# A change to a kernel

A Trainium2 kernel in Tile. Each change is traced through the code before it is run; then its result is given, and at the end why.

## The inputs

From the reference program:

~~~python
kernel_name = 'mk_decoder_postln_d4_seqx_r8_d5ea24'
~~~

The reference program's inputs, by name, type and shape:

~~~text
x: float32 [32, 64, 128]
ctx_1024: float32 [32, 64, 128]
mask_1x1xSxS2_bk0: bool [1, 1, 64, 64]
mask_Bx1x1xS2_ik0: int32 [32, 1, 1, 64]
mask_1x1xSxS2_ik0: int32 [1, 1, 64, 64]
L0_attn_wq: float32 [128, 128]
L0_attn_bq: float32 [128]
L0_attn_wk: float32 [128, 128]
L0_attn_bk: float32 [128]
L0_attn_wv: float32 [128, 128]
L0_attn_bv: float32 [128]
L0_attn_wo: float32 [128, 128]
L0_attn_bo: float32 [128]
L0_xattn_Wq_c: float32 [128, 128]
L0_xattn_bq_c: float32 [128]
L0_xattn_Wk_s: float32 [128, 128]
L0_xattn_bk_s: float32 [128]
L0_xattn_Wv_s: float32 [128, 128]
L0_xattn_bv_s: float32 [128]
L0_xattn_Wq_s: float32 [128, 128]
L0_xattn_bq_s: float32 [128]
L0_xattn_Wk_c: float32 [128, 128]
L0_xattn_bk_c: float32 [128]
L0_xattn_Wv_c: float32 [128, 128]
L0_xattn_bv_c: float32 [128]
L0_xattn_Wg: float32 [128, 256]
L0_xattn_bg: float32 [128]
L0_ffn_wqkv: float32 [2, 128, 1536]
L0_ffn_q_scale: float32 [2, 64]
L0_ffn_k_scale: float32 [2, 64]
L0_ffn_wo: float32 [2, 512, 128]
L0_ffn_ln_g: float32 [2, 128]
L0_ffn_ln_b: float32 [2, 128]
L0_ffn_w1: float32 [2, 128, 682]
L0_ffn_b1: float32 [2, 682]
L0_ffn_w2: float32 [2, 341, 128]
L0_ffn_b2: float32 [2, 128]
L1_attn_wq: float32 [1024, 128]
L1_attn_w_kv_down: float32 [64, 128]
L1_attn_w_k_up: float32 [1024, 64]
L1_attn_w_v_up: float32 [1024, 64]
L1_attn_wo: float32 [128, 1024]
L1_xattn_Wq: float32 [128, 128]
L1_xattn_Wk: float32 [128, 128]
L1_xattn_Wv: float32 [128, 128]
L1_xattn_Wo: float32 [128, 128]
L1_xattn_bo: float32 [128]
L1_ffn_Wr: float32 [8, 128]
L1_ffn_br: float32 [8]
L1_ffn_W1: float32 [8, 512, 128]
L1_ffn_b1: float32 [8, 512]
L1_ffn_W2: float32 [8, 128, 512]
L1_ffn_b2: float32 [8, 128]
L2_attn_Wq: float32 [128, 128]
L2_attn_bq: float32 [128]
L2_attn_Wk: float32 [128, 128]
L2_attn_bk: float32 [128]
L2_attn_Wv: float32 [128, 128]
L2_attn_bv: float32 [128]
L2_attn_Wo: float32 [128, 128]
L2_attn_bo: float32 [128]
L2_xattn_Wq: float32 [128, 128]
L2_xattn_bq: float32 [128]
L2_xattn_Wk: float32 [128, 128]
L2_xattn_bk: float32 [128]
L2_xattn_Wv: float32 [128, 128]
L2_xattn_bv: float32 [128]
L2_xattn_Wo: float32 [128, 128]
L2_xattn_bo: float32 [128]
L2_ffn_gate_w: float32 [128, 8]
L2_ffn_gate_b: float32 [8]
L2_ffn_w1: float32 [8, 128, 512]
L2_ffn_b1: float32 [8, 512]
L2_ffn_w2: float32 [8, 512, 128]
L2_ffn_b2: float32 [8, 128]
L3_attn_Wq: float32 [128, 128]
L3_attn_bq: float32 [128]
L3_attn_Wk: float32 [128, 128]
L3_attn_bk: float32 [128]
L3_attn_Wv: float32 [128, 128]
L3_attn_bv: float32 [128]
L3_attn_Wo: float32 [128, 128]
L3_attn_bo: float32 [128]
L3_attn_token_positions: int32 [256]
L3_xattn_Wq: float32 [128, 128]
L3_xattn_bq: float32 [128]
L3_xattn_Wk: float32 [128, 128]
L3_xattn_bk: float32 [128]
L3_xattn_Wv: float32 [128, 128]
L3_xattn_bv: float32 [128]
L3_ffn_kernel: bfloat16 [128, 128]
L3_ffn_input_scale: float32 [1]
L3_ffn_kernel_scale: float32 [1]
L3_ffn_bias: bfloat16 [128]
~~~

## The kernel

This version passes the check below. Parts that the changes do not touch are left out, as marked.

~~~python
# ... lines 1 to 5 stand in the diff
from concourse import mybir
from concourse._compat import with_exitstack
F32 = mybir.dt.float32
BF16 = mybir.dt.bfloat16
I32 = mybir.dt.int32
U8 = mybir.dt.uint8
AF = mybir.ActivationFunctionType
ALU = mybir.AluOpType
AX = mybir.AxisListType
P = 128
B, S, D = 32, 64, 128
NT = B * S
NBLK = 4
TB = NT // NBLK
BPB = B // NBLK
TPB = TB // P
CAP = 80
NEXP = 8
HID = 341
HCH = ((0, 128), (128, 128), (256, 85))
MASKED = -float(2.0**66)
EPS = 1e-5
def _constants():
    f = np.float32
    p = np.arange(P)
    c = {}
    c["ident"] = np.eye(P, dtype=f)
# ... lines 33 to 39 stand in the diff
    c["ebase"] = np.broadcast_to(np.arange(8, dtype=f) * f(CAP), (P, 8))
    c["slots"] = np.broadcast_to(np.arange(NEXP * CAP, dtype=f), (P, NEXP * CAP))
    c["slotc"] = np.arange(P, dtype=f)[:, None] + np.arange(8, dtype=f)[None, :] * f(CAP)
    pos = np.arange(S, dtype=f)
    sgn8 = np.where(p % 2 == 0, f(-1), f(1))[:, None]
    th0 = pos[:, None] / np.exp(
        (f(2.0) * np.arange(4, dtype=f) / f(8) * f(math.log(10000.0))).astype(f)
    )
    th3 = pos[:, None] * (f(1.0) / f(10000.0) ** (np.arange(0, 8, 2, dtype=f) / f(8)))
    for name, th in (("r0", th0), ("r3", th3)):
        th = th.astype(f)[:, (p % 8) // 2].T
        cos, sin = np.cos(th), np.sin(th) * sgn8
        s8 = f(1.0 / math.sqrt(8))
        c[name] = np.concatenate([cos * s8, sin * s8, cos, sin], 1)
    d64 = np.arange(64)
    sgn64 = np.where(d64 < 32, f(-1), f(1))[None, :]
    inv = f(1.0) / f(10000.0) ** (np.arange(0, 64, 2, dtype=f) / f(64))
    fr = pos[:, None] * inv[None, :]
    fr = np.concatenate([fr, fr], 1).astype(f)
    cos, sin = np.cos(fr), np.sin(fr) * sgn64
    tab = np.concatenate([cos * f(0.125), sin * f(0.125), cos, sin], 1)
    c["r1"] = np.concatenate([tab, tab], 0)
    half = np.arange(0, 64, 2, dtype=f)
    base = (half + f(0.4 * 64)) / f(1.4 * 64)
    power = (pos - f(S // 2)) / f(32.0)
    sc = base[None, :] ** power[:, None]
# ... lines 66 to 78 stand in the diff
    def add(self, name, a):
        a = np.asarray(a)
        assert a.ndim == 2 and a.shape[0] <= self.rows, (name, a.shape)
        self.at[name] = (self.n, a.shape[1], a.shape[0])
        self.n += a.shape[1]
        self.pieces.append(a)
    def array(self):
        out = np.zeros((self.rows, self.n), np.float32)
        for (o, n, r), a in zip(self.at.values(), self.pieces):
            out[:r, o : o + n] = a
        return out
def _packs(i):
    col = lambda v: np.asarray(v).reshape(-1, 1)
    swap = np.arange(P) ^ 1
    packs = {}
    def pack(name, **pieces):
        packs[name] = pk = _Pack(P)
# ... lines 96 to 102 stand in the diff
    pack("const2", **{n: cst[n] for n in late})
    def attn8(name, pre, names, rope=False, bias=True, out=True):
        wq, wk, wv, wo = (np.asarray(i[pre + n]) for n in names[:3] + (names[3] if out else names[2],))
        pc = dict(wq=wq.T, wk=wk.T, wv=wv.T)
# ... lines 107 to 114 stand in the diff
    low = ("wq", "wk", "wv", "wo", "bq", "bk")
    up = ("Wq", "Wk", "Wv", "Wo", "bq", "bk")
    attn8("l0a", "L0_attn_", low, rope=True)
    attn8("l1x", "L1_xattn_", up, bias=False)
    attn8("l2a", "L2_attn_", up)
    attn8("l2x", "L2_xattn_", up)
    attn8("l3a", "L3_attn_", up, rope=True)
    attn8("l3x", "L3_xattn_", up, out=False)
    w = lambda n: np.asarray(i["L0_xattn_" + n])
    pack(
        "l0x", wqc=w("Wq_c").T, wks=w("Wk_s").T, wvs=w("Wv_s").T, wqs=w("Wq_s").T,
        wkc=w("Wk_c").T, wvc=w("Wv_c").T, wg0=w("Wg")[:, :128].T, wg1=w("Wg")[:, 128:].T,
        bqc=col(w("bq_c")), bks=col(w("bk_s")), bqs=col(w("bq_s")), bkc=col(w("bk_c")),
        bg=col(w("bg")),
        bv=np.concatenate([np.broadcast_to(w("bv_s"), (64, 128)), np.broadcast_to(w("bv_c"), (64, 128))]),
    )
    w = lambda n: np.asarray(i["L0_ffn_" + n])
    for l in range(2):
        pc = dict(wqkv=w("wqkv")[l])
        pc["wo"] = w("wo")[l].reshape(4, 128, 128).transpose(1, 0, 2).reshape(128, 512)
        pc["w1"] = w("w1")[l]
        for j, (o, n) in enumerate(HCH):
            pc[f"w2_{j}"] = w("w2")[l][o : o + n]
            pc[f"b1a_{j}"] = col(w("b1")[l][o : o + n])
            pc[f"b1g_{j}"] = col(w("b1")[l][HID + o : HID + o + n])
        pc.update(g=col(w("ln_g")[l]), b=col(w("ln_b")[l]))
        pack(f"l0f{l}", **pc)
    w = lambda n: np.asarray(i["L1_attn_" + n])
    pack(
        "l1a", wq=w("wq").T, down=w("w_kv_down").T, kup=w("w_k_up").T, vup=w("w_v_up").T,
        wo=w("wo").T.reshape(8, 128, 128).transpose(1, 0, 2).reshape(128, 1024),
    )
    f1 = lambda n: np.asarray(i["L1_ffn_" + n])
    f2 = lambda n: np.asarray(i["L2_ffn_" + n])
    chunked = lambda b: b.reshape(8, 4, 128).transpose(2, 0, 1).reshape(128, 32)
    pack("l1f", wr=f1("Wr").T, b1=chunked(f1("b1")), b2=f1("b2"))
    pack("l2f", wr=f2("gate_w"), b1=chunked(f2("b1")))
    packs["rows"] = rows = _Pack(1)
    row = lambda v: np.asarray(v).reshape(1, -1)
    for n, key in (
        ("l0a_bo", "L0_attn_bo"), ("l1x_bo", "L1_xattn_bo"), ("l2a_bo", "L2_attn_bo"),
        ("l2x_bo", "L2_xattn_bo"), ("l3a_bo", "L3_attn_bo"), ("l0a_bv", "L0_attn_bv"),
        ("l2a_bv", "L2_attn_bv"), ("l2x_bv", "L2_xattn_bv"), ("l3a_bv", "L3_attn_bv"),
        ("l3x_bv", "L3_xattn_bv"), ("l1f_br", "L1_ffn_br"), ("l2f_br", "L2_ffn_gate_b"),
        ("s_in", "L3_ffn_input_scale"), ("s_k", "L3_ffn_kernel_scale"),
    ):
        rows.add(n, row(i[key]))
    w = lambda n: np.asarray(i["L0_ffn_" + n])
    rot = (np.arange(64) + 32) % 64
    for l in range(2):
        rows.add(f"l0f_b2{l}", row(w("b2")[l]))
        qs, ks = w("q_scale")[l], w("k_scale")[l]
        rows.add(f"qk{l}", row(np.concatenate([qs, qs[rot], ks, ks[rot]])))
    return packs
def _host(i):
    packs = _packs(i)
    arrays = {n: pk.array() for n, pk in packs.items()}
# ... lines 172 to 177 stand in the diff
    f1 = lambda n: np.asarray(i["L1_ffn_" + n])
    f2 = lambda n: np.asarray(i["L2_ffn_" + n])
    arrays["l1f_w1"] = f1("W1").transpose(0, 2, 1)
    arrays["l1f_w2"] = f1("W2").transpose(0, 2, 1).reshape(8, 4, 128, 128).transpose(0, 2, 1, 3)
    arrays["l2f_w1"] = f2("w1")
    arrays["l2f_w2"] = f2("w2").reshape(8, 4, 128, 128).transpose(0, 2, 1, 3)
    arrays["l2f_b2"] = f2("b2").reshape(1, NEXP * D)
    arrays["l3f_k"] = np.asarray(i["L3_ffn_kernel"])
    arrays["l3f_b"] = np.asarray(i["L3_ffn_bias"]).reshape(1, D)
    arrays["m1"] = np.asarray(i["mask_1x1xSxS2_bk0"]).reshape(S, S)
    arrays["m3p"] = np.asarray(i["mask_Bx1x1xS2_ik0"]).reshape(1, B * S)
    arrays["m3s"] = np.asarray(i["mask_1x1xSxS2_ik0"]).reshape(S, S)
    return {n: np.ascontiguousarray(a) for n, a in arrays.items()}, at
def bc(ap, axis, n):
    ap = ap.unsqueeze(axis)
    shape = list(ap.shape)
    shape[axis] = n
    return ap.to_broadcast(shape)
class Decoder:
    def __init__(self, ctx, tc, ins, at, out):
# ... lines 198 to 207 stand in the diff
        return self.keep.tile(shape, dt, tag=name, name=name, bufs=bufs)
    def once(self, shape, name, dt=F32):
        return self.sb(shape, name, 1, dt)
    def load(self, tile_, src):
        self.nc.sync.dma_start(tile_, src)
    ROTATING = dict(
        dict.fromkeys(("l0x", "l0f0", "l0f1", "l1a"), ("wbig", 2)),
        **dict.fromkeys(("l0a", "l1x", "l2a", "l2x", "l3a", "l3x"), ("wattn", 3)),
    )
    def load_pack(self, name):
        n = self.ins[name].shape[1]
        tag, bufs = self.ROTATING.get(name, ("w_" + name, 1))
        t = self.keep.tile([P, n], F32, tag=tag, name="w_" + name, bufs=bufs)
        src = self.ins[name]
        if src.shape[0] == 1:
            src = src[0].partition_broadcast(P)
        self.load(t[:, :n], src)
        return {k: t[:r if r > 1 else P, o : o + w] for k, (o, w, r) in self.at[name].items()}
    def mm(self, out, lhsT, rhs, start=True, stop=True):
        self.nc.tensor.matmul(out, lhsT=lhsT, rhs=rhs, start=start, stop=stop)
    def tt(self, out, a, b, op, eng=None):
        (eng or self.nc.vector).tensor_tensor(out=out, in0=a, in1=b, op=op)
    def setup(self):
        nc = self.nc
        self.c = self.load_pack("const0")
        self.xt, self.xT = [], []
        w = {}
        w["l0a"] = self.load_pack("l0a")
        for b in range(NBLK):
            xT = self.const([P, TB], "xT", bufs=6)
            self.load(xT, self.ins["xT"][:, b * TB : (b + 1) * TB])
            x = self.const([P, TPB, D], "x", bufs=6)
            self.load(x, self.ins["x"][:, b * TPB : (b + 1) * TPB, :])
            self.xT.append(xT)
            self.xt.append(x)
            if b == 0:
                self.rows = self.load_pack("rows")
        self.ctxT = []
        w["l0x"] = self.load_pack("l0x")
        for b in range(NBLK):
            c = self.const([P, TB], f"ctxT{b}")
            self.load(c, self.ins["ctxT"][:, b * TB : (b + 1) * TB])
            self.ctxT.append(c)
        self.c.update(self.load_pack("const1"))
# ... lines 252 to 263 stand in the diff
        nc.gpsimd.memset(self.nhalf, -0.5)
        self.v8 = []
        for n in range(2):
            v = self.const([P, BPB, 8, 2, 9], f"v8_{n}")
            nc.gpsimd.memset(v, 0.0)
            nc.gpsimd.memset(v[0:64, :, :, 0, 8:9], 1.0)
            nc.gpsimd.memset(v[64:128, :, :, 1, 8:9], 1.0)
            self.v8.append(v)
    def rstd(self, var, n):
        nc = self.nc
        r = self.sb([P, TPB], "rstd", 4)
        nc.gpsimd.tensor_scalar(r[:, :n], var, EPS, None, ALU.add)
        self.tt(r[:, :n], r[:, :n], self.nhalf[:, :n], ALU.pow, nc.gpsimd)
        return r
    def layernorm(self, z, last=False):
        nc = self.nc
        st = self.sb([P, TPB, 6], "bnst", 3)
        mv = self.sb([P, TPB, 2], "bnmv", 3)
        for t in range(TPB):
            nc.vector.bn_stats(st[:, t, :], z[:, t, :])
            nc.vector.bn_aggr(mv[:, t, :], st[:, t, :])
        r = self.rstd(mv[:, :, 1], TPB)
        x = self.const([P, TPB, D], "x", bufs=6)
        for t in range(TPB):
            nc.vector.tensor_scalar(
                x[:, t, :], z[:, t, :], mv[:, t, 0:1], r[:, t : t + 1], ALU.subtract, ALU.mult
            )
        if last:
            return x, None
        return x, self.transposed(x)
    def transposed(self, x):
        ps = self.ps("M", "xTps")
        for t in range(TPB):
            self.nc.tensor.transpose(ps[:, t * P : (t + 1) * P], x[:, t, :], self.ident)
        xT = self.const([P, TB], "xT", bufs=6)
        self.nc.scalar.copy(xT, ps)
        return xT
    def residual(self, x, row):
# ... lines 302 to 381 stand in the diff
        for j in range(n):
            self.nc.tensor.transpose(ps[:, j * P : (j + 1) * P], flat[:, j * P : (j + 1) * P], self.ident)
# ... lines 384 to 449 stand in the diff
            m = s.shape[1]
            mx = self.sb([P, m], "mx8", 4)
            nc.vector.tensor_reduce(mx, s, AX.X, ALU.max)
            self.tt(d, s, bc(mx, 2, S), ALU.subtract)
        nc.scalar.activation(dst, dst, AF.Exp)
        sm = self.sb([P, n], "rec", 3)
        nc.vector.tensor_reduce(sm, dst, AX.X, ALU.add)
        nc.vector.reciprocal(sm, sm)
        self.tt(dst, dst, bc(sm, 2, S), ALU.mult, nc.gpsimd)
    def gated_xattn(self, name):
        nc = self.nc
        w = self.w[name]
        s = 1.0 / math.sqrt(D)
        hbg = self.once([P, 1], "hbg")
        nc.vector.tensor_scalar(hbg, w["bg"], 0.5, None, ALU.mult)
        new = []
        for blk in range(NBLK):
            xT, cT = self.xT[blk], self.ctxT[blk]
            pr = {}
            for n, src, sc in (("qc", xT, s), ("ks", cT, 1.0), ("qs", cT, s), ("kc", xT, 1.0)):
                ps = self.ps("M", "proj")
                self.mm(ps, w["w" + n], src)
                pr[n] = self.sb([P, TB], "f512", 8)
                nc.vector.tensor_scalar(pr[n], ps, w["b" + n], sc, ALU.add, ALU.mult)
            v = self.sb([P, BPB, D], "f1024", 6)
            for h in range(2):
                ps = self.ps("M", "vps")
                for j in range(4):
                    t = slice((4 * h + j) * S, (4 * h + j + 1) * S)
                    self.mm(ps[0:64, j * D : (j + 1) * D], cT[:, t], w["wvs"])
                    self.mm(ps[64:128, j * D : (j + 1) * D], xT[:, t], w["wvc"])
                self.tt(v[:, 4 * h : 4 * h + 4, :], ps.rearrange("p (b d) -> p b d", d=D), bc(w["bv"], 1, 4), ALU.add)
            ps = self.ps("S", "sx")
            s4 = ps.rearrange("p (n u k) -> p n u k", u=2, k=S)
            for b in range(BPB):
                o, t = slice(64 * (b % 2), 64 * (b % 2) + 64), slice(b * S, (b + 1) * S)
                self.mm(s4[o, b // 2, 0, :], pr["qc"][:, t], pr["ks"][:, t])
                self.mm(s4[o, b // 2, 1, :], pr["qs"][:, t], pr["kc"][:, t])
            p = self.sb([P, 8, S], "p8", 4)
            self.softmax(p, [(p, ps.rearrange("p (h k) -> p h k", k=S))], 8)
            pT = self.probs_T(p, 4)
            cps = [self.ps("O", "c2s"), self.ps("Y", "s2c")]
            for u in range(2):
                g = slice(64 * u, 64 * u + 64)
# ... lines 494 to 496 left out
            c0, c1 = (self.sb([P, TB], "f512", 8) for _ in range(2))
            nc.scalar.copy(c0, cps[0])
            nc.scalar.copy(c1, cps[1])
            gp = self.ps("M", "gate")
            self.mm(gp, w["wg0"], c0, True, False)
            self.mm(gp, w["wg1"], c1, False, True)
            th = self.sb([P, TB], "f512", 8)
# ... lines 504 to 507 left out
            zp = self.ps("M", "zps")
# ... lines 509 to 513 left out
        self.xt, self.xT = [a for a, _ in new], [b for _, b in new]
    def rope64(self, ps, tab, dst, rn=None):
# ... lines 516 to 518 left out
        t1 = self.sb([P, 8, 64], "f512", 8)
        t2 = self.sb([P, 8, 64], "f512", 8)
# ... lines 521 to 531 left out
    def attn64(self, qT, kT, v, nh, wo, y):
        nc = self.nc
        pr = self.sb([P, nh, 2, S], f"p64_{nh}", 2)
        parts = []
        for u in range(2):
            g = slice(64 * u, 64 * u + 64)
            ps = self.ps("S", "s64")[:, : nh * S].rearrange("p (n k) -> p n k", k=S)
# ... lines 539 to 546 left out
        flat = pr.rearrange("p n u k -> p (n u) k")
        for c in range(nh // 4):
            pT = self.probs_T(flat[:, 8 * c : 8 * c + 8, :], 4)
            ops = self.ps("O", "o64").rearrange("p (n q) -> p n q", q=P)
# ... lines 551 to 559 left out
    def local_transformer(self, names):
# ... lines 561 to 567 left out
        new = []
        for l, name in enumerate(names):
            w = self.w[name]
            nxt = []
            for blk in range(NBLK):
                x = cur[blk]
                hp = self.ps("M", "hps")
# ... lines 575 to 577 left out
                hT = self.sb([P, TB], "f512", 8)
                nc.scalar.copy(hT, hp)
                y = self.ps("Y", "y64")
                wv = w["wqkv"][:, 1024:1536].rearrange("p (n u d) -> p n u d", u=2, d=64)
# ... lines 582 to 586 left out
                        ps = self.ps("M", "qkps")
                        self.mm(ps, hT[:, tok], w["wqkv"][:, c * 512 : (c + 1) * 512])
                        sq = self.sb([P, 8, 64], "f512", 8)
# ... lines 590 to 600 left out
                    vp = self.ps("M", "v64").rearrange("p (b n d) -> p b n d", b=2, d=64)
# ... lines 602 to 605 left out
                    v = self.sb([P, 2, 4, 64], "f512", 8)
# ... lines 607 to 610 left out
                sh = self.ps("M", "shps")[:, 0:256].rearrange("p (t d) -> p t d", d=64)
                st = self.sb([P, TPB, 2, 6], "bnst2", 2)
                mv = self.sb([P, TPB, 2], "bnmv", 3)
# ... lines 614 to 620 left out
                hn = self.sb([P, TPB, D], "f512", 8)
# ... lines 622 to 626 left out
                tp = self.ps("M", "hnT")
                for t in range(TPB):
                    nc.tensor.transpose(tp[:, t * P : (t + 1) * P], hn[:, t, :], self.ident)
                hT = self.sb([P, TB], "f512", 8)
                nc.vector.tensor_scalar(hT, tp, w["g"], w["b"], ALU.mult, ALU.add)
                y = self.ps("Y", "y2")
                hs = []
                for j, (o, n) in enumerate(HCH):
                    ap, gp = self.ps("S", "aps"), self.ps("M", "gps")
                    self.mm(gp[:n], w["w1"][:, HID + o : HID + o + n], hT)
                    self.mm(ap[:n], w["w1"][:, o : o + n], hT)
                    ge = self.sb([P, TB], "f512", 8)
# ... lines 639 to 653 left out
        self.xt, self.xT = [a for a, _ in new], [b for _, b in new]
    def latent_attn(self, name):
        nc = self.nc
        w = self.w[name]
        tab = self.c["r1"]
        new = []
        for blk in range(NBLK):
            xT = self.xT[blk]
            lp = self.ps("M", "latps")
# ... lines 663 to 665 left out
            y = self.ps("Y", "y64")
            wv = w["vup"].rearrange("p (n u d) -> p n u d", u=2, d=64)
# ... lines 668 to 673 left out
                        ps = self.ps("M", "qkps")
# ... lines 675 to 680 left out
                    vp = self.ps("M", "v64").rearrange("p (n d) -> p n d", d=64)
# ... lines 682 to 688 left out
        self.xt, self.xT = [a for a, _ in new], [b for _, b in new]
    def route(self, blk, wr, br, oh, gate=None):
        nc = self.nc
        ps = self.ps("M", "rps")[:, 0 : TPB * 8].rearrange("p (t e) -> p t e", e=8)
# ... lines 693 to 695 left out
        mx = self.sb([P, TPB], "rmx", 4)
        self.tt(lg, ps, bc(br, 1, TPB), ALU.add)
        nc.vector.tensor_reduce(mx, lg, AX.X, ALU.max)
        if gate is not None:
# ... lines 700 to 705 left out
            mx = gate
# ... lines 707 to 719 left out
    def dense_experts(self, name):
# ... lines 721 to 723 left out
        for blk in range(NBLK):
            oh = self.sb([P, TPB, 8], "oh", 4)
            self.route(blk, w["wr"], self.rows["l1f_br"], oh)
            tp = self.ps("M", "ohT")
# ... lines 728 to 731 left out
            bp = self.ps("Y", "b2ps")
# ... lines 733 to 738 left out
        new = []
# ... lines 740 to 742 left out
                h = self.sb([P, 4, TB], "f2048", 3)
                for c in range(4):
                    ps = self.ps(("S", "M")[c % 2], "hps")
# ... lines 746 to 755 left out
                tmp = self.sb([P, TPB, D], "f512", 8)
# ... lines 757 to 760 left out
        self.xt, self.xT = [a for a, _ in new], [b for _, b in new]
    def capacity_experts(self, name):
# ... lines 763 to 767 left out
        for blk in range(NBLK):
# ... lines 769 to 773 left out
        inc, tot = self.ps("M", "inc"), self.ps("M", "tot")
# ... lines 775 to 793 left out
        d0, d1 = self.ps("O", "disp0"), self.ps("Y", "disp1")
# ... lines 795 to 803 left out
        b2 = self.once([CAP, NEXP, D], "l2f_b2")
        self.load(b2.rearrange("p e d -> p (e d)"), self.ins["l2f_b2"][0].partition_broadcast(CAP))
        eo = self.once([CAP, NEXP, D], "eo")
        for e in range(NEXP):
            w1, w2 = self.expert_weights(name, e)
            hp = self.ps("S", "hps")[:, 0 : 4 * CAP].rearrange("p (c n) -> p c n", n=CAP)
            for c in range(4):
                self.mm(hp[:, c, :], w1[:, c * P : (c + 1) * P], disp[:, e * CAP : (e + 1) * CAP])
            h = self.sb([P, 4, CAP], "f512", 8)
            self.tt(h, hp, bc(w["b1"][:, 4 * e : 4 * e + 4], 2, CAP), ALU.add)
            nc.scalar.activation(h, h, AF.Gelu_apprx_tanh)
            ep = self.ps("M", "eps")[0:CAP, 0:D]
            for c in range(4):
                self.mm(ep, h[:, c, :], w2[:, c, :], c == 0, c == 3)
            self.tt(eo[:, e, :], ep, b2[:, e, :], ALU.add)
        new = []
        for blk in range(NBLK):
            sp = self.ps("PT", "slotT")
            for t in range(TPB):
                n = blk * TPB + t
                self.mm(sp[0:CAP, t * P : (t + 1) * P], slot[:, n : n + 1].to_broadcast([P, CAP]), self.ident)
            st = self.sb([CAP, TB], "slotT", 2)
            nc.scalar.copy(st, sp[0:CAP, :])
            secT = [self.sb([CAP, 4, TB], "f2048", 3) for _ in range(2)]
            for e in range(NEXP):
                nc.vector.tensor_scalar(
                    secT[e // 4][:, e % 4, :], st, self.c["slotc"][0:CAP, e : e + 1], None, ALU.is_equal
                )
            y = self.ps("Y", "y2")
# ... lines 833 to 836 left out
            for t in range(TPB):
                n = blk * TPB + t
                nc.vector.scalar_tensor_tensor(
                    z[:, t, :], y[:, t * P : (t + 1) * P], gate[:, n : n + 1], self.xt[blk][:, t, :], ALU.mult, ALU.add
                )
            new.append(self.layernorm(z))
        self.xt, self.xT = [a for a, _ in new], [b for _, b in new]
    def masks(self):
        nc = self.nc
        m8 = self.once([P, S], "m1_u8", U8)
        for r in range(2):
            self.load(m8[64 * r : 64 * r + 64, :], self.ins["m1"])
        self.mask1 = self.const([P, S], "mask1", BF16)
        nc.vector.tensor_scalar(self.mask1, m8, 0.0, MASKED, ALU.is_equal, ALU.mult)
        s32 = self.once([P, S], "m3s_i32", I32)
        for r in range(2):
# ... lines 853 to 863 stand in the diff
        nc = self.nc
        p = self.sb([P, 4], "sparts", 2)
        nc.vector.reciprocal(p[:, 0:1], s)
        nc.vector.tensor_scalar(p[:, 1:2], p[:, 0:1], -1.0, None, ALU.mult)
        self.high(p[:, 2:3], s)
        self.tt(p[:, 3:4], s, p[:, 2:3], ALU.subtract)
        return p
    def quotient(self, v, x, p, n):
        nc = self.nc
        h = self.sb([P, n], "f512", 8)
        e = self.sb([P, n], "f512", 8)
        nc.vector.tensor_scalar(v, x, p[:, 0:1], None, ALU.mult)
        self.high(h, v)
        low = self.sb([P, n], "f512", 8)
        self.tt(low, v, h, ALU.subtract, nc.gpsimd)
        nc.vector.scalar_tensor_tensor(e, h, p[:, 2:3], x, ALU.mult, ALU.subtract)
        for a, s in ((h, 3), (low, 2), (low, 3)):
            nc.vector.scalar_tensor_tensor(e, a, p[:, s : s + 1], e, ALU.mult, ALU.add)
        nc.vector.scalar_tensor_tensor(v, e, p[:, 1:2], v, ALU.mult, ALU.add)
    def to_e4m3fn(self, dst, v, n):
        nc = self.nc
        m = self.sb([P, n], "f512", 8)
        r = self.sb([P, n], "f512", 8)
        nc.vector.tensor_scalar(m.bitcast(I32), v.bitcast(I32), 0x7F800000, None, ALU.bitwise_and)
        nc.vector.tensor_scalar(m, m, 2.0**-6, 1.5 * 2.0**20, ALU.max, ALU.mult)
        self.tt(r, v, m, ALU.add)
        self.tt(r, r, m, ALU.subtract)
        nc.vector.tensor_scalar(v.bitcast(I32), r.bitcast(I32), 0x7FFFFFFF, None, ALU.bitwise_and)
        nc.vector.tensor_scalar(v, v, 480.0, 3e38, ALU.is_ge, ALU.mult)
        nc.vector.tensor_scalar(v, v, 3e38, None, ALU.mult)
        self.tt(v, v, v, ALU.subtract)
        self.tt(dst, r, v, ALU.add)
    def fp8_linear(self):
        nc = self.nc
        kin = self.once([P, D], "kin", BF16)
        self.load(kin, self.ins["l3f_k"])
        bias = self.once([P, D], "fbias", BF16)
        self.load(bias, self.ins["l3f_b"][0].partition_broadcast(P))
        sc = self.once([P, 1], "fscale")
        self.tt(sc, self.rows["s_in"], self.rows["s_k"], ALU.mult)
        p_in, p_k = self.scale_parts(self.rows["s_in"]), self.scale_parts(self.rows["s_k"])
        kv = self.sb([P, D], "kv", 1)
        kf = self.once([P, D], "kf")
        nc.vector.tensor_copy(kf, kin)
        self.quotient(kv, kf, p_k, D)
        kq = self.once([P, D], "kq", BF16)
        self.to_e4m3fn(kq, kv, D)
        new = []
        for blk in range(NBLK):
            xb = self.sb([P, TB], "xb", 2, BF16)
            nc.scalar.copy(xb, self.xT[blk])
            v = self.sb([P, TB], "f512", 8)
            self.quotient(v, xb, p_in, TB)
            q = self.sb([P, TB], "xq", 2, BF16)
            self.to_e4m3fn(q, v, TB)
            y = self.ps("Y", "y2")
# ... lines 920 to 922 left out
            nc.vector.tensor_scalar(yb, y.rearrange("p (t d) -> p t d", d=D), sc, None, ALU.mult)
            self.tt(yb, yb, bc(bias, 1, TPB), ALU.add)
            z = self.sb([P, TPB, D], "z", 2)
            self.tt(z, yb, self.xt[blk], ALU.add)
            new.append(self.layernorm(z, last=True))
        self.xt = [a for a, _ in new]
    def store(self):
        o = self.out.rearrange("(t p) d -> p t d", p=P)
        for b in range(NBLK):
            self.nc.sync.dma_start(o[:, b * TPB : (b + 1) * TPB, :], self.xt[b])
@with_exitstack
def decoder_kernel(ctx: ExitStack, tc: tile.TileContext, ins, at, out):
    k = Decoder(ctx, tc, ins, at, out)
    k.setup()
    rows = k.rows
    x, c = (lambda b: k.xT[b]), (lambda b: k.ctxT[b])
    s8 = 1.0 / math.sqrt(8)
    sub = [
        lambda: k.attn8("l0a", x, rope=k.c["r0"], bv=rows["l0a_bv"], bo=rows["l0a_bo"], mask=("all", k.causal)),
        lambda: k.gated_xattn("l0x"),
        lambda: k.local_transformer(("l0f0", "l0f1")),
# ... lines 944 to 950 stand in the diff
        lambda: k.attn8("l3x", c, scale=s8, bv=rows["l3x_bv"], mask=("batch", k.mask3), has_out=False),
        lambda: k.fp8_linear(),
    ]
    ahead = {1: "l2x", 2: "l0f1", 3: "l1a", 5: "l3a", 7: "l3x"}
# ... lines 955 to 961 stand in the diff
    k.store()
def kernel(**inputs):
    import concourse.bacc as bacc
    from concourse.bass_utils import run_bass_kernel_spmd
    arrays, at = _host(inputs)
    nc = bacc.Bacc("TRN2", target_bir_lowering=False, num_devices=1)
    ins = {
        n: nc.dram_tensor(f"in_{n}_dram", a.shape, mybir.dt.from_np(a.dtype), kind="ExternalInput").ap()
        for n, a in arrays.items()
    }
    out = nc.dram_tensor("out_0_dram", (NT, D), F32, kind="ExternalOutput").ap()
    with tile.TileContext(nc) as tc:
        decoder_kernel(tc, ins, at, out)
    r = run_bass_kernel_spmd(nc, [{f"in_{n}_dram": a for n, a in arrays.items()}], core_ids=[0])
    return r.results[0]["out_0_dram"].reshape(B, S, D)
~~~

## The check

Each version is built for the chip and then run in the instruction-level simulator with its race detector on. The run must end, and the outputs must be finite and agree with the reference within bounds. A version can fail by a data race, a semaphore race, a deadlock, NaN or inf, wrong values, a read of memory that it has not written, or a refusal by the build. The simulator fills memory that was never written with NaN and refuses most reads of bytes that still belong to an earlier tile. Tile gives a tile its slot at its first write; tiles of one tag take their slots in the order in which the code first writes them, while other ready work may be reordered; a deadlock over slots is found when the kernel is built. The race detector takes semaphore waits and drains, with what follows from them, as order. Queue order serves between TensorE's matmuls and transposes, except in the row-tile case below; on another engine it does not order a compute instruction's write after an earlier compute instruction's read, whatever the distance. It also counts as data races, when nothing orders them, two engines on one PSUM bank and 32-partition quadrant, reads included; two matmuls from different row tiles of one tiling mode into one bank and quadrant; and two Pool instructions in which different Q7 cores both read or both write the same 16 partitions, the cores being counted from each operand's start partition. A wait on an engine's compute instruction covers its earlier compute instructions. Most reads of SBUF or PSUM bytes last written under another tensor's name are refused, padding included.

## Change 1, to the kernel above

~~~diff
--- before.py
+++ after.py
@@ -1,5 +1,6 @@
 import math
 from contextlib import ExitStack
+import ml_dtypes
 import numpy as np
 import concourse.bass as bass
 import concourse.tile as tile
@@ -33,7 +34,7 @@
     c["ident2"] = (p[:, None] % 64 == p[None, :] % 64).astype(f)
     q, k = p % 64, np.arange(64)
     c["causal"] = np.where(k[None, :] <= q[:, None], f(0), f(MASKED)).astype(f)
-    c["head8"] = ((p[:, None] % 64) // 8 == np.arange(8)[None, :]).astype(f)
+    c["head4"] = ((p[:, None] % 32) // 8 == np.arange(4)[None, :]).astype(f)
     c["shift"] = ((p[:, None] + 1 == p[None, :]) & (p[None, :] % 64 != 0)).astype(f)
     c["tri"] = (p[:, None] <= p[None, :]).astype(f)
     c["rank8"] = np.broadcast_to(f(8) - np.arange(8, dtype=f), (P, 8))
@@ -66,13 +67,19 @@
     sc = np.concatenate([sc, sc], 1).astype(f)
     tab = np.concatenate([cos * sc * f(8), sin * sc * f(8), cos / sc, sin / sc], 1)
     c["xpos"] = np.concatenate([tab, tab], 0)
+    return {n: np.ascontiguousarray(v, f) for n, v in c.items()}
+def _alibi():
+    f = np.float32
+    k = np.arange(64)
     start = 2 ** (-(2 ** -(math.log2(16) - 3)))
     slopes = np.array([start * start**i for i in range(16)], dtype=f)
     diff = k[None, :] - k[:, None]
     ali = slopes[:, None, None] * diff[None].astype(f)
-    ali = np.where(diff[None] <= 0, ali, f(MASKED))
-    c["alibi"] = ali.reshape(2, 8, 64, 64).transpose(0, 2, 1, 3).reshape(P, 512)
-    return {n: np.ascontiguousarray(v, f) for n, v in c.items()}
+    ali = np.where(diff[None] <= 0, ali, f(MASKED)).transpose(1, 0, 2).reshape(64, 1024).astype(f)
+    hi = ali.astype(ml_dtypes.bfloat16)
+    mid = (ali - hi.astype(f)).astype(ml_dtypes.bfloat16)
+    low = (ali - hi.astype(f) - mid.astype(f)).astype(ml_dtypes.bfloat16)
+    return np.concatenate([np.concatenate([hi, mid], 0), np.concatenate([low, low], 0)], 1)
 class _Pack:
     def __init__(self, rows):
         self.rows, self.n, self.at, self.pieces = rows, 0, {}, []
@@ -96,7 +103,7 @@
         for n, a in pieces.items():
             pk.add(n, a)
     cst = _constants()
-    first = ("ident", "ident2", "causal", "head8", "r0")
+    first = ("ident", "ident2", "causal", "head4", "r0")
     late = ("slots", "slotc", "ebase", "rank8", "tri")
     pack("const0", **{n: cst[n] for n in first})
     pack("const1", **{n: v for n, v in cst.items() if n not in first + late})
@@ -107,8 +114,8 @@
         if out:
             pc["wo"] = wo.T
         if bias:
-            bq, bk = (np.asarray(i[pre + n]) for n in names[4:6])
-            pc.update(bq=col(bq), bk=col(bk))
+            bq, bk, bv = (np.asarray(i[pre + n]) for n in names[4:6] + ("bv",))
+            pc.update(bq=col(bq), bk=col(bk), bv=col(bv))
         if rope:
             pc.update(wqs=wq[swap].T, wks=wk[swap].T, bqs=col(bq[swap]), bks=col(bk[swap]))
         pack(name, **pc)
@@ -172,6 +179,7 @@
     at = {n: pk.at for n, pk in packs.items()}
     x = np.asarray(i["x"]).reshape(NT, D)
     ctx = np.asarray(i["ctx_1024"]).reshape(NT, D)
+    arrays["alibi"] = _alibi()
     arrays["x"] = x.reshape(NT // P, P, D).transpose(1, 0, 2)
     arrays["xT"] = x.T
     arrays["ctxT"] = ctx.T
@@ -198,10 +206,14 @@
         self.tc, self.nc, self.ins, self.at, self.out = tc, tc.nc, ins, at, out
         pool = lambda name, **k: ctx.enter_context(tc.tile_pool(name=name, bufs=1, **k))
         self.keep, self.work = pool("keep"), None
-        self.psum = pool("psum", space=bass.MemoryType.PSUM)
+        self.psum = None
     BUFS = dict(S=2, PT=2, O=1, Y=1, M=2)
+    BUFS8 = dict(S=2, G=3, O=1)
     def ps(self, tag, name):
         return self.psum.tile([P, 512], F32, tag=tag, name=name, bufs=self.BUFS[tag])
+    def ps8(self, tag, name):
+        n = 1024 if tag == "S" else 512
+        return self.psum.tile([P, n], F32, tag=tag, name=name, bufs=self.BUFS8[tag])
     def sb(self, shape, tag, bufs, dt=F32):
         return self.work.tile(shape, dt, tag=tag, name=tag, bufs=bufs)
     def const(self, shape, name, dt=F32, bufs=1):
@@ -252,12 +264,16 @@
         for n in ("l0f0", "l1x", "l1f"):
             w[n] = self.load_pack(n)
         self.c.update(self.load_pack("const2"))
+        self.alibi = self.const([P, 2048], "alibi", BF16)
+        self.load(self.alibi, self.ins["alibi"])
         for n in ("l2a", "l2f"):
             w[n] = self.load_pack(n)
         self.w = w
         self.ident = self.c["ident"]
         self.ident2 = self.const([P, P], "ident2", BF16)
         nc.vector.tensor_copy(self.ident2, self.c["ident2"])
+        self.identb = self.const([P, P], "identb", BF16)
+        nc.vector.tensor_copy(self.identb, self.c["ident"])
         self.causal = self.const([P, 64], "causal", BF16)
         nc.vector.tensor_copy(self.causal, self.c["causal"])
         self.nhalf = self.const([P, 64], "nhalf")
@@ -302,80 +318,6 @@
         r = self.sb([P, TPB, D], "resid", 2)
         self.tt(r, x, bc(row, 1, TPB), ALU.add, self.nc.gpsimd)
         return r
-    def attn8_prep(self, blk, w, src, rope, scale, bv):
-        nc = self.nc
-        xT = self.xT[blk]
-        def proj(wname, bname, sname):
-            ps = self.ps("M", "proj")
-            self.mm(ps, w[wname], (xT if wname[1] == "q" else src)[:, :])
-            o = self.sb([P, TB], "f512", 8)
-            if rope is None:
-                if bname in w:
-                    nc.vector.tensor_scalar(o, ps, w[bname], sname, ALU.add, ALU.mult)
-                else:
-                    nc.scalar.mul(o, ps, sname)
-                return o
-            cos, sin = sname
-            ps2 = self.ps("M", "proj2")
-            self.mm(ps2, w[wname + "s"], (xT if wname[1] == "q" else src)[:, :])
-            v3 = lambda t: t.rearrange("p (b s) -> p b s", s=S)
-            t1 = self.sb([P, TB], "f512", 8)
-            nc.vector.scalar_tensor_tensor(v3(o), v3(ps), w[bname], bc(cos, 1, BPB), ALU.add, ALU.mult)
-            nc.vector.scalar_tensor_tensor(v3(t1), v3(ps2), w[bname + "s"], bc(sin, 1, BPB), ALU.add, ALU.mult)
-            self.tt(o, o, t1, ALU.add, nc.gpsimd)
-            return o
-        if rope is None:
-            qT, kT = proj("wq", "bq", scale), proj("wk", "bk", 1.0)
-        else:
-            qT = proj("wq", "bq", (rope[:, 0:64], rope[:, 64:128]))
-            kT = proj("wk", "bk", (rope[:, 128:192], rope[:, 192:256]))
-        kx = []
-        for h in range(2):
-            k = self.sb([P, 8, TB // 2], "f2048", 3)
-            for i in range(8):
-                nc.vector.tensor_scalar(
-                    k[:, i, :], kT[:, h * 256 : (h + 1) * 256], self.c["head8"][:, i : i + 1], None, ALU.mult
-                )
-            kx.append(k)
-        ps = self.ps("M", "vps")
-        p3 = ps.rearrange("p (b h d) -> p b h d", h=8, d=8)
-        wv = w["wv"].rearrange("p (h u d) -> p h u d", u=2, d=8)
-        for b in range(BPB):
-            for u in range(2):
-                self.mm(p3[64 * u : 64 * u + 64, b], src[:, b * S : (b + 1) * S], wv[:, :, u, :])
-        v = self.v8[blk % 2]
-        for u in range(2):
-            r = slice(64 * u, 64 * u + 64)
-            if bv is None:
-                nc.scalar.copy(v[r, :, :, u, 0:8], p3[r])
-            else:
-                row = bv.rearrange("p (h u d) -> p h u d", u=2, d=8)[r, :, u, :]
-                self.tt(v[r, :, :, u, 0:8], p3[r], bc(row, 1, BPB), ALU.add)
-        return qT, kx, v
-    def attn8_probs(self, blk, pair, r, prep, mask):
-        nc = self.nc
-        qT, kx, _ = prep
-        ps = self.ps("S", "s8")
-        g = slice(64 * r, 64 * r + 64)
-        s3 = ps.rearrange("p (h k) -> p h k", k=S)
-        kind, m = mask
-        if kind == "all":
-            self.mm(s3, self.ident2[g, :], bc(m[g, :], 1, 8), True, False)
-        elif kind == "heads":
-            self.mm(ps, self.c["ident2"][g, :], m[g, :], True, False)
-        for b2 in range(2):
-            b = 2 * pair + b2
-            o = slice(64 * b2, 64 * b2 + 64)
-            if kind == "batch":
-                self.mm(s3[o], self.ident2[g, 0:64], bc(m[g, blk * BPB + b, :], 1, 8), True, False)
-            kb = kx[b // 4][g, :, (b % 4) * S : (b % 4 + 1) * S]
-            self.mm(s3[o], qT[g, b * S : (b + 1) * S], kb, kind is None, True)
-        mx = self.sb([P, 8], "mx8", 4)
-        nc.vector.tensor_reduce(mx, s3, AX.X, ALU.max)
-        pr = self.sb([P, 8, S], "p8", 4)
-        self.tt(pr, s3, bc(mx, 2, S), ALU.subtract)
-        nc.scalar.activation(pr, pr, AF.Exp)
-        return pr
     def probs_T(self, pr, n):
         ps = self.ps("PT", "ptps")
         flat = pr.rearrange("p h k -> p (h k)")
@@ -384,66 +326,230 @@
         o = self.sb([P, n, P], "pT", 4)
         self.nc.scalar.copy(o, ps[:, : n * P].rearrange("p (n q) -> p n q", q=P))
         return o
+    def attn8_prep(self, blk, w, src, rope, scale):
+        nc = self.nc
+        xT = self.xT[blk]
+        head = self.c["head4"]
+        kx = self.sb([P, 4, TB], "kx", 2)
+        qT = self.sb([P, TB], "q8", 2)
+        v3 = lambda t: t.rearrange("p (b s) -> p b s", s=S)
+        def proj(wname, x):
+            ps = self.ps8("G", "proj")
+            self.mm(ps, w[wname], x)
+            return ps
+        def turned(wname, bname, x, tab, o):
+            ps, ps2 = proj(wname, x), proj(wname + "s", x)
+            t1 = self.sb([P, TB], "rot", 2)
+            nc.vector.scalar_tensor_tensor(v3(o), v3(ps), w[bname], bc(tab[:, 0:64], 1, BPB), ALU.add, ALU.mult)
+            nc.vector.scalar_tensor_tensor(
+                v3(t1), v3(ps2), w[bname + "s"], bc(tab[:, 64:128], 1, BPB), ALU.add, ALU.mult
+            )
+            self.tt(o, o, t1, ALU.add, nc.gpsimd)
+        def q_part():
+            if rope is not None:
+                turned("wq", "bq", xT, rope[:, 0:128], qT)
+            elif "bq" in w:
+                nc.vector.tensor_scalar(qT, proj("wq", xT), w["bq"], scale, ALU.add, ALU.mult)
+            else:
+                nc.scalar.mul(qT, proj("wq", xT), scale)
+        def k_part():
+            bias = None
+            if rope is not None:
+                ps = self.sb([P, TB], "k8", 2)
+                turned("wk", "bk", src, rope[:, 128:256], ps)
+            else:
+                ps = proj("wk", src)
+                if "bk" in w:
+                    bias = self.bkx
+            for j in range(4):
+                h = head[:, j : j + 1]
+                if j % 2:
+                    if bias is not None:
+                        nc.scalar.activation(kx[:, j, :], ps, AF.Identity, bias=bias[:, j : j + 1], scale=h)
+                    else:
+                        nc.scalar.mul(kx[:, j, :], ps, h)
+                elif bias is not None:
+                    nc.vector.tensor_scalar(kx[:, j, :], ps, w["bk"], h, ALU.add, ALU.mult)
+                else:
+                    nc.vector.tensor_scalar(kx[:, j, :], ps, h, None, ALU.mult)
+        def v_part():
+            p3 = self.ps8("G", "vps").rearrange("p (b h d) -> p b h d", h=8, d=8)
+            wv = w["wv"].rearrange("p (h u d) -> p h u d", u=2, d=8)
+            for b in range(BPB):
+                for u in range(2):
+                    self.mm(p3[64 * u : 64 * u + 64, b], src[:, b * S : (b + 1) * S], wv[:, :, u, :])
+            for u in range(2):
+                r = slice(64 * u, 64 * u + 64)
+                nc.scalar.copy(self.v8[blk % 2][r, :, :, u, 0:8], p3[r])
+        return (qT, kx, self.v8[blk % 2]), (q_part, k_part, v_part)
+    def attn8_scores(self, blk, pp, gg, prep, mask):
+        nc = self.nc
+        qT, kx, _ = prep
+        ps = self.ps8("S", "s8")
+        kind, m = mask
+        for h in range(2):
+            o = ps[:, h * 512 : (h + 1) * 512]
+            o4 = o.rearrange("p (n h k) -> p n h k", n=2, k=S)
+            g = 2 * gg + h
+            if kind == "all":
+                self.mm(o.rearrange("p (h k) -> p h k", k=S), self.identb, bc(m, 1, 8), True, False)
+            elif kind == "batch":
+                n = blk * 4 + 2 * pp
+                self.mm(o4, self.identb, bc(m[:, n : n + 2, :], 2, 4), True, False)
+            elif kind == "heads":
+                o2 = o.rearrange("p (n c) -> p n c", n=2)
+                self.mm(o2, self.ident2, bc(m[:, g * 256 : (g + 1) * 256], 1, 2), True, False)
+                self.mm(o2, self.ident2[0:64, :], bc(m[0:64, 1024 + g * 256 : 1024 + (g + 1) * 256], 1, 2), False, False)
+        for i in range(2):
+            for h in range(2):
+                r = slice(64 * gg + 32 * h, 64 * gg + 32 * h + 32)
+                for b2 in range(2):
+                    t = slice((4 * pp + 2 * i + b2) * S, (4 * pp + 2 * i + b2 + 1) * S)
+                    c = h * 512 + i * 256
+                    o = ps[64 * b2 : 64 * b2 + 64, c : c + 256].rearrange("p (h k) -> p h k", k=S)
+                    self.mm(o, qT[r, t], kx[r, :, t], kind is None and i == 0, i == 1)
+        s3 = ps.rearrange("p (h k) -> p h k", k=S)
+        mx = self.sb([P, 16], "mx8", 4)
+        nc.vector.tensor_reduce(mx, s3, AX.X, ALU.max)
+        pr = self.sb([P, 16, S], "p8", 4)
+        self.tt(pr, s3, bc(mx, 2, S), ALU.subtract)
+        nc.scalar.activation(pr, pr, AF.Exp)
+        return pr
+    def attn8_turn(self, pr):
+        flat = pr.rearrange("p h k -> p (h k)")
+        out = []
+        for h in range(2):
+            ps = self.ps8("G", "ptps").rearrange("p (n q) -> p n q", q=P)
+            for j in range(4):
+                c = (4 * h + j) * P
+                self.nc.tensor.transpose(ps[:, j, :], flat[:, c : c + P], self.ident)
+            o = self.sb([P, 4, P], "pT", 6)
+            self.nc.scalar.copy(o, ps)
+            out.append(o)
+        return out
+    def layernorm8(self, z):
+        nc = self.nc
+        st = self.sb([P, TPB, 6], "bnst", 3)
+        mv = self.sb([P, TPB, 2], "bnmv", 3)
+        for t in range(TPB):
+            nc.vector.bn_stats(st[:, t, :], z[:, t, :])
+            nc.vector.bn_aggr(mv[:, t, :], st[:, t, :])
+        r = self.rstd(mv[:, :, 1], TPB)
+        nb = self.sb([P, TPB], "nb", 3)
+        nc.vector.scalar_tensor_tensor(nb, mv[:, :, 0], -1.0, r[:, 0:TPB], ALU.mult, ALU.mult)
+        x = self.const([P, TPB, D], "x", bufs=6)
+        for t in range(TPB):
+            nc.scalar.activation(x[:, t, :], z[:, t, :], AF.Identity, bias=nb[:, t : t + 1], scale=r[:, t : t + 1])
+        return x
     def attn8(self, name, src, rope=None, scale=1.0, bv=None, bo=None, mask=(None, None), has_out=True):
         nc = self.nc
         w = self.w[name]
-        new = []
-        prep = {0: self.attn8_prep(0, w, src(0), rope, scale, bv)}
-        for blk in range(NBLK):
+        if "bk" in w and rope is None:
+            self.bkx = self.once([P, 4], "bkx")
+            nc.vector.tensor_scalar(self.bkx, self.c["head4"], w["bk"], None, ALU.mult)
+        if has_out and "bv" in w:
+            ps = self.ps8("G", "bvps")
+            self.mm(ps[:, 0:D], w["bv"].to_broadcast([P, P]), w["wo"])
+            row = self.once([P, D], "borow")
+            self.tt(row, ps[:, 0:D], bo, ALU.add)
+        else:
+            row = bo if has_out else bv
+        LAG = 2
+        steps = {}
+        at = lambda n, f: steps.setdefault(n, []).append(f)
+        prep, prs, pTs, os_, zs, rs = {}, {}, {}, {}, {}, {}
+        new = {}
+        def turn(n):
+            pTs[n] = self.attn8_turn(prs.pop(n))
+        def values(n):
+            m, gg = divmod(n, 2)
+            blk, pp = divmod(m, 2)
+            if gg == 0:
+                os_[m] = self.ps8("O", "o8")
+            o, v = os_[m], prep[blk][2]
+            for i in range(2):
+                for h in range(2):
+                    for j in range(2):
+                        hp = 4 * gg + 2 * h + j
+                        c = i * 144 + hp * 18
+                        for b2 in range(2):
+                            self.mm(
+                                o[64 * b2 : 64 * b2 + 64, c : c + 18],
+                                pTs[n][h][:, 2 * i + j, 64 * b2 : 64 * b2 + 64],
+                                v[:, 4 * pp + 2 * i + b2, hp].rearrange("p u d -> p (u d)"),
+                            )
+            pTs.pop(n)
+            if gg:
+                normal(m)
+        def normal(m):
+            o3 = os_.pop(m)[:, 0:288].rearrange("p (n h d) -> p n h d", n=2, d=9)
+            rec = self.sb([P, 2, 16], "rec", 3)
+            nc.vector.reciprocal(rec, o3[:, :, :, 8])
+            a = self.sb([P, 2, D], "a256", 3)
+            self.tt(a.rearrange("p n (h d) -> p n h d", d=8), o3[:, :, :, 0:8], bc(rec, 3, 8), ALU.mult)
+            os_[m] = a
+        def turn_a(m):
+            ps = self.ps8("G", "aT")
+            a = os_.pop(m)
+            for i in range(2):
+                nc.tensor.transpose(ps[:, i * P : (i + 1) * P], a[:, i, :], self.ident)
+            aT = self.sb([P, 2, P], "aT", 2)
+            nc.scalar.copy(aT, ps[:, 0:256].rearrange("p (n q) -> p n q", q=P))
+            os_[m] = aT
+        def block_z(blk):
+            x = self.xt[blk]
+            if row is not None:
+                x = self.residual(x, row)
+            rs[blk] = x
+            zs[blk] = self.sb([P, TPB, D], "z", 2)
+        def out(m):
+            blk, i = divmod(m, 2)
+            if i == 0:
+                block_z(blk)
+            z, x = (t[:, 2 * i : 2 * i + 2, :] for t in (zs[blk], rs[blk]))
             if has_out:
-                y = self.ps("Y", "y8")
+                ps = self.ps8("G", "y8")
+                aT = os_.pop(m)
+                for j in range(2):
+                    self.mm(ps[:, j * D : (j + 1) * D], aT[:, j, :], w["wo"])
+                self.tt(z, ps[:, 0:256].rearrange("p (t d) -> p t d", d=D), x, ALU.add)
             else:
-                ya = self.sb([P, TPB, D], "f512", 8)
-            prs = {}
-            units = [(p_, r) for p_ in range(4) for r in range(2)]
-            LAG = 2
-            for n in range(len(units) + LAG):
-                if n < len(units):
-                    prs[n] = self.attn8_probs(blk, *units[n], prep[blk], mask)
-                if n == 4 and blk + 1 < NBLK:
-                    prep[blk + 1] = self.attn8_prep(blk + 1, w, src(blk + 1), rope, scale, bv)
+                self.tt(z, os_.pop(m), x, ALU.add, nc.gpsimd)
+            if i == 1:
+                new[blk] = [self.layernorm8(zs.pop(blk)), None]
+        def turn_x(blk):
+            ps = self.ps8("G", "xTps")
+            for t in range(TPB):
+                nc.tensor.transpose(ps[:, t * P : (t + 1) * P], new[blk][0][:, t, :], self.ident)
+            xT = self.const([P, TB], "xT", bufs=6)
+            nc.scalar.copy(xT, ps)
+            new[blk][1] = xT
+        with self.tc.manual_schedule(engines={mybir.EngineType.PE}):
+            prep[0], parts = self.attn8_prep(0, w, src(0), rope, scale)
+            for p_ in parts:
+                p_()
+            N = 4 * NBLK
+            for n in range(N + LAG + 4):
+                blk, pair = divmod(n, 4)
+                if n < N:
+                    prs[n] = self.attn8_scores(blk, pair // 2, pair % 2, prep[blk], mask)
+                    if blk + 1 < NBLK:
+                        if pair == 0:
+                            prep[blk + 1], parts = self.attn8_prep(blk + 1, w, src(blk + 1), rope, scale)
+                        else:
+                            parts[pair - 1]()
                 m = n - LAG
-                if m < 0:
-                    continue
-                pair, r = units[m]
-                pT = self.probs_T(prs.pop(m), 4)
-                if r == 0:
-                    o = self.ps("O", "o8")
-                v = prep[blk][2]
-                for b2 in range(2):
-                    for j in range(4):
-                        hp = 4 * r + j
-                        self.mm(
-                            o[64 * b2 : 64 * b2 + 64, hp * 18 : hp * 18 + 18],
-                            pT[:, j, 64 * b2 : 64 * b2 + 64],
-                            v[:, 2 * pair + b2, hp].rearrange("p u d -> p (u d)"),
-                        )
-                if r == 0:
-                    continue
-                o3 = o[:, 0:144].rearrange("p (h d) -> p h d", d=9)
-                rec = self.sb([P, 16], "rec", 3)
-                nc.vector.reciprocal(rec, o3[:, :, 8])
-                if has_out:
-                    a = self.sb([P, D], "a128", 3)
-                else:
-                    a = ya[:, pair, :]
-                self.tt(a.rearrange("p (h d) -> p h d", d=8), o3[:, :, 0:8], bc(rec, 2, 8), ALU.mult)
-                if has_out:
-                    pa = self.ps("M", "aT")
-                    nc.tensor.transpose(pa[:, 0:P], a, self.ident)
-                    aT = self.sb([P, P], "aT", 3)
-                    nc.scalar.copy(aT, pa[:, 0:P])
-                    self.mm(y[:, pair * P : (pair + 1) * P], aT, w["wo"])
-            x = self.xt[blk]
-            if bo is not None:
-                x = self.residual(x, bo)
-            z = self.sb([P, TPB, D], "z", 2)
-            if has_out:
-                self.tt(z, y.rearrange("p (t d) -> p t d", d=D), x, ALU.add)
-            else:
-                self.tt(z, ya, x, ALU.add, nc.gpsimd)
-            new.append(self.layernorm(z))
-        self.xt, self.xT = [a for a, _ in new], [b for _, b in new]
+                if m > 0 and m % 2 == 0 and m <= N and has_out:
+                    turn_a(m // 2 - 1)
+                if 0 <= m < N:
+                    turn(m)
+                if m > 0 and m % 2 == 0 and m <= N:
+                    out(m // 2 - 1)
+                if 0 <= m < N:
+                    values(m)
+                if m > 4 and m % 4 == 2:
+                    turn_x(m // 4 - 1)
+        self.xt, self.xT = [new[b][0] for b in range(NBLK)], [new[b][1] for b in range(NBLK)]
     def softmax(self, dst, parts, n):
         nc = self.nc
         for k, (d, s) in enumerate(parts):
@@ -853,11 +959,13 @@
             self.load(s32[64 * r : 64 * r + 64, :], self.ins["m3s"])
         sub = self.once([P, S], "m3s", BF16)
         nc.vector.tensor_scalar(sub, s32, 0.0, MASKED, ALU.is_equal, ALU.mult)
-        p32 = self.once([P, B, S], "m3p_i32", I32)
-        self.load(p32.rearrange("p b k -> p (b k)"), self.ins["m3p"][0].partition_broadcast(P))
-        self.mask3 = self.const([P, B, S], "mask3", BF16)
+        p32 = self.once([P, B // 2, S], "m3p_i32", I32)
+        m3 = self.ins["m3p"][0].rearrange("(n u k) -> u n k", u=2, k=S)
+        for u in range(2):
+            self.load(p32[64 * u : 64 * u + 64], m3[u].partition_broadcast(64))
+        self.mask3 = self.const([P, B // 2, S], "mask3", BF16)
         nc.vector.tensor_scalar(self.mask3, p32, 0.0, MASKED, ALU.is_equal, ALU.mult)
-        self.tt(self.mask3, self.mask3, bc(sub, 1, B), ALU.min)
+        self.tt(self.mask3, self.mask3, bc(sub, 1, B // 2), ALU.min)
     def high(self, dst, v):
         self.nc.vector.tensor_scalar(dst.bitcast(I32), v.bitcast(I32), -4096, None, ALU.bitwise_and)
     def scale_parts(self, s):
@@ -944,7 +1052,7 @@
         lambda: k.latent_attn("l1a"),
         lambda: k.attn8("l1x", c, scale=s8, bo=rows["l1x_bo"], mask=("all", k.mask1)),
         lambda: k.dense_experts("l1f"),
-        lambda: k.attn8("l2a", x, scale=s8, bv=rows["l2a_bv"], bo=rows["l2a_bo"], mask=("heads", k.c["alibi"])),
+        lambda: k.attn8("l2a", x, scale=s8, bv=rows["l2a_bv"], bo=rows["l2a_bo"], mask=("heads", k.alibi)),
         lambda: k.attn8("l2x", c, scale=s8, bv=rows["l2x_bv"], bo=rows["l2x_bo"]),
         lambda: k.capacity_experts("l2f"),
         lambda: k.attn8("l3a", x, rope=k.c["r3"], bv=rows["l3a_bv"], bo=rows["l3a_bo"], mask=("all", k.causal)),
@@ -955,7 +1063,10 @@
     for n, s in enumerate(sub):
         if n in ahead:
             k.w[ahead[n]] = k.load_pack(ahead[n])
-        with tc.tile_pool(name=f"work{n}", bufs=1) as k.work:
+        with (
+            tc.tile_pool(name=f"work{n}", bufs=1) as k.work,
+            tc.tile_pool(name=f"psum{n}", bufs=1, space=bass.MemoryType.PSUM) as k.psum,
+        ):
             if n == 0:
                 k.masks()
             s()
~~~

### Trace

1. The hunks in diff order.
 - Imports: `ml_dtypes` is added.
 - `_constants`: `head8` [128,8] becomes `head4` [128,4]. `alibi` moves to `_alibi()`, a bf16 [128,2048] array.
 - Packs: `first` names `head4`, and biased attn8 packs gain a `bv` column. `_host` gains `arrays["alibi"]`.
 - `__init__`: the PSUM pool becomes per-sublayer. `BUFS8` is S=2 of [P,1024], G=3, O=1.
 - `setup`: `self.alibi` and `self.identb` are added.
 - attn8 is rewritten: prep, scores, turn, `layernorm8` and a PE-ordered pipeline. New or changed tags include kx 2, q8 2, rot 2, k8 2, p8 4, pT 6, a256 3, aT 2, nb 3.
 - `masks`: `mask3` becomes [P,16,64], with batch parity on the partition halves.
 - The l2a lambda takes `k.alibi`, and the sublayer loop opens `psum{n}`.

2. PSUM space. An S tile is 1024 × 4 = 4096 B, two banks. Two S tiles take 4 banks, G 3 and O 1: 8 in all. The other sublayers use at most 2+2+1+1+2 = 8. Does any attn8 path still call `self.ps`? `layernorm8` and `turn_x` use `ps8` or none, and neither `residual` nor `masks` shows a PSUM call. `setup` ran before any pool, and its printed lines allocate none.

3. SBUF. The keep pool gains 4096 B (alibi) and 256 B (identb). It loses 2048 B (fp32 alibi in const1) and 2048 B (mask3), so it is about level. Attn8 work tiles: kx 16 KiB, p8 16, pT 12, q8, rot, k8, z and resid 4 each, a256 3, aT 2, about 69 KiB. The old set was f512 16, f2048 24, p8 8, pT 8, z and resid 8, about 64, and `m3p_i32` drops from 8 to 4. Growth is small and the total cannot be formed.

4. Score row tiles. `r = slice(64 * gg + 32 * h, ...)` and `c = h * 512 + i * 256`. For gg=0: h=0 uses rows 0–31 into bank 0 of the tile, h=1 rows 32–63 into bank 1. For gg=1 the rows are 64–95 and 96–127. Could two row tiles meet in one bank? Within a unit, h fixes both the row tile and the bank. Across units, slot n%2 matches gg = n%2, and DVE reads the tile between uses. Start 96 is listed as a legal tile position in the Trainium skill's TensorE page, with 0, 32 and 64.

5. The masks precede the scores. "all" and "batch" use K=128. "heads" adds a K=64 matmul on rows 0–63, while gg=1 scores sit on rows 64–127 of the same banks. Is that a pair of row tiles? The tile sizes differ (64 rows by 128 columns against 32 by 64), so it is not one tiling mode, and the check names only one mode. Queue order serves, provided the detector reads mode that way. This remains a small risk.

6. Accumulate flags. With a mask, `True` covers the whole bank and all 128 partitions, and later matmuls add. With no mask (l2x), i=0 starts at columns 0–255 on the b2 half, which clears the bits of the whole bank in those two quadrants. The i=1 matmul writes columns 256–511 without start, so it finds clear bits and overwrites. The Trainium skill's PSUM page states exactly this clearing. The order i=0 before i=1 holds: it is the code order of matmuls on one bank of one tile, and PE is under `manual_schedule` as well.

7. Values. Each value matmul has start True and K=128. It clears bits but not earlier columns, and nothing accumulates. Columns are `i * 144 + hp * 18`. gg=0 gives hp 0–3 and gg=1 gives 4–7, so 0–287 is fully written on both halves before `normal` reads it.

8. Head indices. The score column order is (h, i, j4, k). Turn chunk `4*h + j` with j = 2i+jj gives head pair 4gg+2h+jj. The global head is 4(2gg+h)+2jj+u = 2hp+u, matching v's `(h u d)` split. The batch is 4pp+2i+b2 in `t`, in `v[:, 4 * pp + 2 * i + b2, hp]`, and in output tile 2pp+i. These agree.

9. Mask data. `mask3` index `blk * 4 + 2 * pp + i` with half b2 is batch 8blk+4pp+2i+b2. The host order `(n u k)` matches it, and `p32` is filled by both u halves. For alibi, `ident2` sums rows q and q+64, hi plus mid, and `ident2[0:64, :]` adds low once. Columns `g * 256` select heads 4g to 4g+3. MASKED is a power of two, exact in bf16 with zero remainders. The operands are bf16 on both sides.

10. Bias folding. Probabilities sum to one after division, so `bv @ wo + bo` is the right row. `w["bv"].to_broadcast([P, P])` yields that row on every partition. l1x has no `bv`, so its row is `bo`. l3x has no output product, so its row is `bv`. The K bias is `(ps+bk)*h` on even j and `ps*h + bkx` on odd j, the same value. `bkx` is written before its first read and only when `rope is None`, the only case that sets `bias`.

11. `k_part` has VectorE and ScalarE reading one G bank. Could they collide? The chip would raise an error even for reads. Tile serialises same-bank accesses by two engines within a tensor, so the pair is ordered.

12. Pipeline trips (m = n−2).
 - n=0: scores 0, prep of block 1 created. n=1, 2, 3: q, k, v parts.
 - m=1: values(1) ends with normal(0). m=2: turn_a(0), turn(2), out(0), values(2).
 - m=4: out(1) and layernorm8 of block 0. m=6: turn_x(0).
 - Last: m=16 out(7), m=18 turn_x(3). The loop runs to n=21, m=19, so all four blocks finish.

13. Slots against the fixed PE order.
 - p8: n needs n−4, turned at step n−2. At most three are live of four.
 - kx of block b+1 is written at n=4b+2. Block b−1's last score is n=4b−1.
 - v8 of b+1 is written at 4b+3. The last values of b−1 are at 4b+1.
 - The O tile of m+1 waits for normal(m), whose PE inputs come earlier.
 - G readers need, among others, pT, aT, kx or z slots, these freed by earlier PE work.
 - The third new xT (n=16) needs old xT 0, whose readers were in block 0's prep. The third new x needs old x 0, read by block 0's residual.
 No cycle appears.

14. `layernorm8`: nb = (mean × −1) × r and `z*r + nb`, with [P,1] fp32 operands on ScalarE; this equals the old form. `nc.scalar.mul(kx, ps, h)` takes a [P,1] scale. ACTIVATE accepts pointer scales; whether this wrapper does is not printed.

15. Pool changeover. Each PSUM pool closes with its work pool, and Tile's releases order the next user. Names read later (`xT`, `x`) live in `keep`. `self.c["ident2"]` remains, and printed lines no longer read `head8`.

16. Weighing. Every index and flag traced agrees, and no certain fault was found. The riskiest access is the unmasked i=1 write without start, closed by the bank-wide clear of i=0 plus PE code order. The residual risks are the mixed-mode matmuls of "heads" and builder acceptance of row base 96 or an AP in `scalar.mul`. The forecast is a pass.

Verdict before the run: it passes the check (chance of passing: 77 in 100).

### Result

The version passed the check.

## Why change 1 passed

A near version failed with a data race:

~~~text
PsumBankConflict: PSUM bank conflict (core 0): PE WRITE(s8_192) and the earlier PE WRITE(s8_192) both use PSUM bank 3, partitions 0-31, and nothing orders them: the earlier instruction is PE instruction #26 and engine PE is only synchronized with PE instructions through #21. PSUM collision: two Tensor Engine matmuls from different row tiles (stationary operands at SBUF partitions 0 and 32, tiling mode 32x64) write the same PSUM bank quadrant (partitions 0-63 and 0-63) without ordering. The PE array runs different row tiles of one tiling mode concurrently; on trn2 this is NRT error 1004 (PSUM_COLLISION) at 4 or more fp32 columns per matmul and silently wrong sums at 1-2 columns.
[cut]
~~~

From that version to this one (the hunks that bear on the fault; 3 others are left out):

~~~diff
--- before.py
+++ after.py
@@ -390,18 +390,23 @@
         for h in range(2):
             o = ps[:, h * 512 : (h + 1) * 512]
-            o3 = o.rearrange("p (h k) -> p h k", k=S)
+            o4 = o.rearrange("p (n h k) -> p n h k", n=2, k=S)
+            g = 2 * gg + h
             if kind == "all":
-                self.mm(o3, self.identb, bc(m, 1, 8), True, False)
+                self.mm(o.rearrange("p (h k) -> p h k", k=S), self.identb, bc(m, 1, 8), True, False)
             elif kind == "batch":
-                self.mm(o3, self.identb, bc(m[:, blk * 4 + pair, :], 1, 8), True, False)
+                n = blk * 4 + 2 * pp
+                self.mm(o4, self.identb, bc(m[:, n : n + 2, :], 2, 4), True, False)
             elif kind == "heads":
-                self.mm(o, self.ident2, m[:, h * 512 : (h + 1) * 512], True, False)
-                self.mm(o, self.ident2[0:64, :], m[0:64, 1024 + h * 512 : 1024 + (h + 1) * 512], False, False)
-        for g in (0, 2, 1, 3):
-            r = slice(32 * g, 32 * g + 32)
-            for b2 in range(2):
-                t = slice((2 * pair + b2) * S, (2 * pair + b2 + 1) * S)
-                o = ps[64 * b2 : 64 * b2 + 64, g * 256 : (g + 1) * 256].rearrange("p (h k) -> p h k", k=S)
-                self.mm(o, qT[r, t], kx[r, :, t], kind is None, True)
+                o2 = o.rearrange("p (n c) -> p n c", n=2)
+                self.mm(o2, self.ident2, bc(m[:, g * 256 : (g + 1) * 256], 1, 2), True, False)
+                self.mm(o2, self.ident2[0:64, :], bc(m[0:64, 1024 + g * 256 : 1024 + (g + 1) * 256], 1, 2), False, False)
+        for i in range(2):
+            for h in range(2):
+                r = slice(64 * gg + 32 * h, 64 * gg + 32 * h + 32)
+                for b2 in range(2):
+                    t = slice((4 * pp + 2 * i + b2) * S, (4 * pp + 2 * i + b2 + 1) * S)
+                    c = h * 512 + i * 256
+                    o = ps[64 * b2 : 64 * b2 + 64, c : c + 256].rearrange("p (h k) -> p h k", k=S)
+                    self.mm(o, qT[r, t], kx[r, :, t], kind is None and i == 0, i == 1)
         s3 = ps.rearrange("p (h k) -> p h k", k=S)
         mx = self.sb([P, 16], "mx8", 4)
~~~

The easiest place to break is the score matmuls, which contract 32 rows each and so sit in four row tiles. Each [P,1024] S tile spans two banks. The passing code uses `r = slice(64 * gg + 32 * h, 64 * gg + 32 * h + 32)` and `c = h * 512 + i * 256`: within a unit, `h` fixes both the row tile and the bank. With gg=0, rows 0–31 write only the first bank and rows 32–63 only the second; with gg=1, rows 64–95 and 96–127 do the same.

The near version took four row groups in one unit, `for g in (0, 2, 1, 3)`, and wrote columns `g * 256`. Groups 0 and 1 (rows 0 and 32) both fell in columns 0–511, one bank, with only group 2 between them and nothing to wait on. The message names that case: stationary operands at partitions 0 and 32, mode 32x64, bank 3. Queue order on PE does not serve across row tiles of one mode, as the message and the Trainium skill's PSUM page both say. Between units that share a slot, the VectorE reads of the scores stand between the writers.

The trace in hindsight. The forecast was right. Step 4 decided it, by showing that `h` fixes row tile and bank.

The step 13 numbers hold on recount: "At most three are live of four" is right for p8, and "kx of block b+1 is written at n=4b+2. Block b−1's last score is n=4b−1" also holds. One clause there is loose: the z slots are not freed by PE work itself, since `layernorm8` reads z on VectorE and ScalarE; the conclusion that no cycle appears stands. 

Step 3 rests on an unformed total, and step 14 on an unprinted wrapper; the pass settles both for the build and simulator, as it does step 5's doubt over mask and score matmuls of different modes and step 16's doubt over the row base 96. On a chip, step 5 is not run.

To carry over. When matmuls with short contractions are packed into different row tiles, list for each the stationary operand's start partition and the output bank and quadrant, and check that two row tiles of one mode never share a bank and quadrant without a wait or an explicit drain between them.
